# A change to a kernel

A Trainium2 kernel in raw Bass. Each change is traced through the code before it is run; then its result is given, and at the end why.

## The inputs

From the reference program:

~~~python
kernel_name = 'mk_sandwich_d1_jaxref_r8_dd99a0'
~~~

The reference program's inputs, by name, type and shape:

~~~text
L0_attn_hidden_states: float32 [16, 512, 128]
L0_attn_Wq: float32 [128, 1024]
L0_attn_Wk: float32 [128, 256]
L0_attn_Wv: float32 [128, 256]
L0_attn_Wo: float32 [1024, 128]
L0_attn_Wg1: float32 [128, 16]
L0_attn_Wg2: float32 [16, 256]
L0_attn_bg2: float32 [256]
L0_attn_g_norm_weight: float32 [64]
L0_ffn_router_w: float32 [8, 128]
L0_ffn_router_b: float32 [8]
L0_ffn_gate_w: float32 [8, 512, 128]
L0_ffn_up_w: float32 [8, 512, 128]
L0_ffn_down_w: float32 [8, 128, 512]
~~~

## The kernel

This version passes the check below. Parts that the changes do not touch are left out, as marked.

~~~python
from contextlib import ExitStack
import numpy as np
import concourse.bass as bass
from concourse import mybir
P = 128
F32 = mybir.dt.float32
U32 = mybir.dt.uint32
I32 = mybir.dt.int32
BF16 = mybir.dt.bfloat16
ALU = mybir.AluOpType
ACT = mybir.ActivationFunctionType
LOG_EXP = "natural_log_exp_and_others"
SILU = "silu_and_others"
AX = mybir.AxisListType.X
D = 64
C = 64
HID = 128
LOW = 16
PAIRS = 2
R = 4
E = 8
FF = 512
FB = FF // P
ROWS = 256
# ... lines 25 to 28 left out
C_IDENT, C_MASK, C_TRI, C_IOTA = 0, 128, 192, 320
# ... lines 30 to 35 left out
DEEP = 4
ACT_TILES = 6
C_BG = C_PAD + PAD_ROWS
C_GN = C_BG + PAIRS
C_RW = C_GN + 1
C_RB = C_RW + E
C_END = C_RB + E
def build(nc, x, wq, wk, wv, wo, wg, wgate, wup, wdown, consts, out):
    S, L, _ = x.shape
    NC = L // C
    NT = L // P
    T = S * L
    CAP = T + ROWS
    TILES = 2 * T // ROWS + E
    TC = T // P // TJ
    ctx = ExitStack()
    with ctx:
        def sb(name, shape, dt=F32):
            return ctx.enter_context(nc.sbuf_tensor(name, shape, dt))
        def ps(name, shape):
            return ctx.enter_context(nc.psum_tensor(name, shape, F32))
        def sem(name):
            return ctx.enter_context(nc.semaphore(name))
        xs_dram = nc.dram_tensor("expert_rows", (E * CAP + ROWS, XW), F32).ap()
        ys_dram = nc.dram_tensor("expert_out", (2 * T + ROWS, HID), F32).ap()
        x1_dram = nc.dram_tensor("after_attention", (T, HID), F32).ap()
        cst = sb("cst", [P, C_END])
        wq_sb = sb("wq_sb", [P, PAIRS, R, P])
        wk_sb = sb("wk_sb", [P, PAIRS, P])
        wv_sb = sb("wv_sb", [P, 2 * PAIRS * D])
        wo_sb = sb("wo_sb", [P, PAIRS * R, HID])
# ... lines 67 to 71 left out
        wdown_sb = sb("wdown_sb", [P, E, FB, HID])
        ident = cst[:, C_IDENT:C_IDENT + P]
        causal = cst[:, C_MASK:C_MASK + C]
        iota8 = cst[:, C_IOTA:C_IOTA + E]
        bg2_sb = cst[:, C_BG:C_BG + PAIRS]
        gn_sb = cst[:, C_GN:C_GN + 1]
        rw_sb = cst[:, C_RW:C_RW + E]
        rb_sb = cst[:, C_RB:C_RB + E]
        ones_row = cst[:, C_ONES:C_ONES + E]
        in_chunk = sb("in_chunk", [P, L])
        tri = sb("tri", [P, P], BF16)
        ones = sb("ones", [P, P], BF16)
# ... lines 84 to 88 left out
        xnT = sb("xnT", [P, L])
        arena = sb("arena", [P, TC, TJ, HID])
        flat = arena[:].rearrange("p n j h -> p (n j h)")
        def gate_view(n):
            return flat[:, n * PAIRS * L:(n + 1) * PAIRS * L].rearrange("p (a l) -> p a l", a=PAIRS)
        absz, relz, run, rel, grow, shrink = (gate_view(n) for n in range(6))
# ... lines 95 to 106 stand in the diff
        rs = sb("rs", [P, 2, 8])
        last_rows = flat[:, 0:2 * NT * XW].rearrange("p (k t w) -> p k t w", k=2, t=NT)
        on = flat[:, 6 * PAIRS * L:6 * PAIRS * L + 8 * P].rearrange("p (b k v) -> p b k v", b=2, k=4)
        oT = sb("oT", [P, 2, PAIRS * R, 2, C])
# ... lines 111 to 123 left out
        both = sb("both", [P, NT, E], BF16)
# ... lines 125 to 142 left out
        end_i = sb("end_i", [P, E], U32)
        xt = sb("xt", [P, 2, XW])
        tail_next = sb("tail_next", [P, 2, 2])
# ... lines 146 to 152 stand in the diff
        tln = sb("tln", [P, 2, TJ])
        trs = sb("trs", [P, DEEP, TJ])
        tmr = sb("tmr", [P, 2, TJ])
        toff = sb("toff", [P, DEEP, TJ])
# ... lines 157 to 166 stand in the diff
        pW = ps("pW", [P, 512])
        eight = [pA[0][:].rearrange("p a c -> p (a c)"), pA[1][:].rearrange("p a c -> p (a c)"), pJ[0][:], pJ[1][:],
                 pW[:], pT[:], pO[0][:].rearrange("p k v -> p (k v)"), pO[1][:].rearrange("p k v -> p (k v)")]
# ... lines 170 to 177 stand in the diff
            return b if b is not None and b < PAIRS * R else None
        def gate_bank(j, p):
            return pO[p][:].rearrange("p k v -> p (k v)") if at_start(j) else pJ[0][:]
        def state_turn(n):
            c = n // 2 - 1 if n % 2 == 0 and n >= 2 else None
            return c
# ... lines 184 to 202 left out
        kv_in = sem("kv_in")
        q_in = sem("q_in")
        rest_in = sem("rest_in")
# ... lines 206 to 212 stand in the diff
        xr_in = sem("xr_in")
        x1_out = sem("x1_out")
        xn_stat = sem("xn_stat")
        xn_rstd = sem("xn_rstd")
        xn_lnv = sem("xn_lnv")
        xn_ready = sem("xn_ready")
# ... lines 219 to 234 left out
        k_ready = sem("k_ready")
        v_psum = sem("v_psum")
        v_ready = sem("v_ready")
        q_psum = sem("q_psum")
        q_ready = sem("q_ready")
        kJ_psum = sem("kJ_psum")
        kJ_ready = sem("kJ_ready")
        upd_psum = sem("upd_psum")
        raw_ready = sem("raw_ready")
        mid_ready = sem("mid_ready")
        a_psum = sem("a_psum")
        a_ready = sem("a_ready")
# ... lines 247 to 251 left out
        on_ready = sem("on_ready")
        ot_psum = sem("ot_psum")
        ot_ready = sem("ot_ready")
# ... lines 255 to 311 left out
        def at_start(j):
            return isinstance(j, int) and j == 0
        def settle(eng):
            eng.sem_inc(settled, 1)
# ... lines 316 to 319 left out
        def wide(ap, *shape):
            return ap.to_broadcast(list(shape))
# ... lines 322 to 326 left out
        def _(sp):
# ... lines 328 to 330 left out
            sp.dma_start(wq_sb[:], wq).then_inc(q_in, 16)
# ... lines 332 to 396 left out
            for n in range(TC):
                sp.dma_start(ya[n], ysum[0, n]).then_inc(a_in[n], 16)
# ... lines 399 to 402 left out
            for n in range(TC):
# ... lines 404 to 407 left out
                sp.dma_start(ob[n], ya[n]).then_inc(c_out, 16)
            sp.wait_ge(c_out, TC * 16)
        @block.tensor
        def _(pe):
            mm, tr = nc.tensor.matmul, nc.tensor.transpose
            def norm_transposes(j, routed=False):
# ... lines 414 to 416 left out
                for t in range(NT):
                    last = tr(pW[:, t * P:(t + 1) * P], xn[:, t, :], ident)
                last.then_inc(xnT_psum, 1)
# ... lines 420 to 422 left out
            def gate_logits(j, p):
                if p == 0:
                    pe.wait_ge(xnT_ready, j + 1)
                elif not at_start(j):
                    pe.wait_ge(relz_ready, j * 2 + 1)
                mm(gate_bank(j, p), w12_sb[:, p, :], xnT[:], start=True, stop=True).then_inc(z_psum, 1)
            def project_keys(j, routed=False):
                if not at_start(j):
                    pe.wait_ge(relz_ready, j * 2 + 2)
                if not at_start(j):
                    pe.wait_ge(an_ready, j * NT - 2)
                for p in range(PAIRS):
                    if p == 1 and routed:
                        pe.wait_ge(base_ready, FIRST + j - 1)
                    mm(pJ[p][:], wk_sb[:, p, :], xnT[:], start=True, stop=True).then_inc(k_psum, 1)
            def project_values(j):
                if not at_start(j):
                    pe.wait_ge(a_ready, j * NC)
                for g in range(NT // 2):
                    for t in range(2):
# ... lines 443 to 489 stand in the diff
                if c >= 2:
                    pe.wait_ge(on_ready, i * NC + c - 1)
                else:
# ... lines 493 to 505 stand in the diff
                if c > 0:
                    pe.wait_ge(ot_ready, i * NC + c)
                for k in range(4):
                    last = tr(pT[:, k * P:(k + 1) * P], on[:, c % 2, k, :], ident)
                last.then_inc(ot_psum, 1)
            def merge_heads(i, t, more):
                pe.wait_ge(ot_ready, i * NC + 2 * t + 2)
                if t == 1 and more:
                    pe.wait_ge(relz_ready, i * 2 + 4)
                elif t == 2:
                    pe.wait_ge(an_ready, i * NT + 1)
                elif t == 3:
                    pe.wait_ge(an_ready, i * NT + 3)
                elif t == 0 and more:
                    pe.wait_ge(xnT_ready, i + 2)
                elif t == 0:
                    pe.wait_ge(an_ready, i * NT)
                for b in range(PAIRS * R):
                    last = mm(merge_bank[t], oT[:, t % 2, b, :, :].rearrange("p a c -> p (a c)"), wo_sb[:, b, :],
                              start=(b == 0), stop=(b == PAIRS * R - 1))
# ... lines 526 to 537 stand in the diff
                    if c > 0:
                        out_transposes(i, c - 1)
                    if more and c in (2, 3):
# ... lines 541 to 547 left out
            def router_transposes(i, n, rows, tiles=WHOLE):
                pe.wait_ge(x1n_ready, FIRST + i * NT + tiles[-1] + 1)
                for t in tiles:
                    last = tr(pJ[1][:, t * P:(t + 1) * P], rows[:, 0, t, 0:HID], ident)
                last.then_inc(x1nT_psum, 1)
            def logits(n, tiles=WHOLE):
                pe.wait_ge(x1nT_ready, FIRST + n + 1)
                for t in tiles:
                    last = mm(pJ[1][:, t * E:(t + 1) * E], x1nT[:, t, :], rw_sb, start=True, stop=True)
                last.then_inc(logit_psum, 1)
            def ranks(n, tiles=WHOLE):
                pe.wait_ge(both_ready, n + 1)
                for t in tiles:
# ... lines 561 to 563 left out
                    mm(o, tri[:], both[:, t, :], start=(t == tiles[0]), stop=True)
                for u in tiles:
                    last = mm(pJ[1][:, NT * E:(NT + 1) * E], ones[:], both[:, u, :],
                              start=(u == tiles[0]), stop=(u == tiles[-1]))
                last.then_inc(rank_psum, 1)
            def keep_busy(count, bank):
                for n in range(count):
                    mm(bank[:, 0:256], blank[:, 0:P], blank[:], start=True, stop=True)
            pe.wait_ge(blank_made, 1)
            keep_busy(20, pJ[1])
            pe.wait_ge(first_in, 16 * len(FIRST_W))
            gate_weights()
            keep_busy(4, pJ[1])
            norm_transposes(0)
            keep_busy(6, pJ[1])
            pe.wait_ge(w12_ready, 1)
            gate_logits(0, 0)
            gate_logits(0, 1)
            pe.wait_ge(kv_in, 16 * len(KV_W))
            project_keys(0)
# ... lines 584 to 592 stand in the diff
                chunks(i, True, routed)
# ... lines 594 to 602 stand in the diff
            chunks(S - 1, False, True)
            pe.wait_ge(base_ready, FIRST + S - 1)
            router_transposes(S - 1, S - 1, last_rows, HALVES[0])
# ... lines 606 to 613 left out
            def rows_transposed(t):
                pe.wait_ge(xt_in, t * 16 + 16)
                for k in range(2):
                    last = tr(pT[:, k * P:(k + 1) * P], xt[:, k, 0:HID], ident)
                last.then_inc(xt_psum, 1)
            pe.wait_ge(tail_in, 16 * len(BIG))
            pe.wait_ge(counts_ready, 1)
            bank = [pA[0][:].rearrange("p a c -> p (a c)"), pA[1][:].rearrange("p a c -> p (a c)"),
# ... lines 622 to 625 left out
            for e in range(E):
                with pe.Fori(0 if e == 0 else ends[e - 1], ends[e]) as t:
                    pe.wait_ge(xt_ready, t + 1)
                    for f in range(FB):
                        pe.wait_ge(h_ready, FIRST + t * FB)
# ... lines 631 to 635 left out
                    for f in range(FB):
                        pe.wait_ge(h_ready, FIRST + t * FB + f + 1)
                        for k in range(2):
                            last = mm(ybank[k], hT[:, f, k * P:(k + 1) * P], wdown_sb[:, e, f, :],
                                      start=(f == 0), stop=(f == FB - 1))
                    last.then_inc(y_psum, 1)
            halves = [slice(0, W // 2), slice(W // 2, W)]
            def lower_experts(n):
                pe.wait_ge(a_in[n], 16)
                if n == 0:
                    pe.wait_ge(h_ready, FIRST + ends[E - 1] * FB)
# ... lines 647 to 668 left out
        def _(act):
# ... lines 670 to 677 left out
            def norm_T(j):
                act.wait_ge(xnT_psum, j + 1)
                a(xnT[:], pW[:], ACT.Copy).then_inc(xnT_ready, 1)
# ... lines 681 to 703 left out
            def key_decays(j, p):
                act.wait_ge(rel_ready, j * 2 + p + 1)
                a(shrink[:, p, :], rel[:, p, :], ACT.Exp, scale=1.0 / GATE_NORMALIZER).then_inc(decay_ready, 1)
            def query_decays(j, p):
                a(grow[:, p, :], rel[:, p, :], ACT.Exp, scale=-1.0 / GATE_NORMALIZER).then_inc(decay_ready, 1)
            def steps_of(j):
                act.wait_ge(steplog_ready, j + 1)
                a(step[:, :, 0:NC - 1], step_log[:, :, 0:NC - 1], ACT.Exp,
                  scale=-1.0 / GATE_NORMALIZER).then_inc(step_ready, 1)
            def values(j, groups=range(NT // 2)):
                for g in groups:
                    act.wait_ge(v_psum, j * 2 + g + 1)
# ... lines 716 to 731 stand in the diff
                a(sq[:, c % 2, :], pO[c % 2][:].rearrange("p k v -> p (k v)"), ACT.Square)\
                    .then_inc(sq_ready, 1)
            def head_scale(i, c):
                act.wait_ge(ss_ready, i * NC + c + 1)
                a(lnss[:, c % 2, :], ss[:, c % 2, :], ACT.Ln, scale=1.0 / D, bias=eps(C_EPS_HEAD))\
# ... lines 737 to 739 left out
            def out_T(i, c):
                act.wait_ge(ot_psum, i * NC + c + 1)
                a(oT[:, (c // 2) % 2, :, c % 2, :], pT[:].rearrange("p (b c) -> p b c", c=C), ACT.Copy,
                  scale=gn_sb[:, 0:1]).then_inc(ot_ready, 1)
# ... lines 744 to 791 left out
            def router_T(n, tiles=WHOLE):
                act.wait_ge(x1nT_psum, n + 1)
                a(x1nT[:, tiles[0]:tiles[-1] + 1, :].rearrange("p t j -> p (t j)"),
                  pJ[1][:, tiles[0] * P:(tiles[-1] + 1) * P], ACT.Copy).then_inc(x1nT_ready, 1)
# ... lines 796 to 848 left out
            a(xtT[:], pT[:, 0:ROWS], ACT.Copy).then_inc(xt_ready, 1)
            def tile(t):
                for f in range(FB):
                    act.wait_ge(up_psum, t * FB + f + 1)
                    act.wait_ge(h_ready, FIRST + t * FB)
                    a(sil[:, f, :], bank[f][:, 0:ROWS], ACT.Silu).then_inc(silu_ready, 1)
                act.wait_ge(xt_psum, FIRST + t + 2)
                a(xtT[:], pT[:, 0:ROWS], ACT.Copy).then_inc(xt_ready, 1)
# ... lines 857 to 859 left out
                for k in range(2):
                    a(y[:, k, :], pO[k][:, 0, :], ACT.Copy, scale=tail[:, k, 0:1]).then_inc(y_ready, 1)
# ... lines 862 to 886 left out
        def _(dve):
# ... lines 888 to 898 left out
            def gate_scan(j, p):
                dve.wait_ge(gate_ready, j * 2 + p + 1)
                v.tensor_tensor_scan(run[:, p, :], in_chunk[:], relz[:, p, :], 0.0, ALU.mult, ALU.add)\
                    .then_inc(run_ready, 1)
            def gate_steps(j):
                dve.wait_ge(rel_ready, j * 2 + 2)
                mid = C // 2 - 1
                rn = run[:].rearrange("p a (n c) -> p a n c", c=C)
                ln = rel[:].rearrange("p a (n c) -> p a n c", c=C)
                v.tensor_tensor(step_log[:, :, 0:NC - 1], ln[:, :, 0:NC - 1, C - 1], rn[:, :, 1:NC, mid], ALU.add)\
                    .then_inc(steplog_ready, 1)
            def keys(j):
# ... lines 911 to 923 stand in the diff
                v.scalar_tensor_tensor(
                    out=qT[:, b // R, :, b % R, :], in0=four[b % 4].rearrange("p (n c) -> p n c", c=C),
                    scalar=0.0, in1=grow[:, b // R, :].rearrange("p (n c) -> p n c", c=C),
# ... lines 927 to 943 stand in the diff
                    if query_turn(n) is not None:
                        query(j, query_turn(n))
                    if state_turn(n) is not None:
                        state(j, state_turn(n))
# ... lines 948 to 958 stand in the diff
                    .then_inc(ss_ready, 1)
                if c + 2 < NC:
                    mask(i, c + 2)
                if last and c == NC - 1:
                    last_norm(i, HALVES[0])
                dve.wait_ge(rs_ready, i * NC + c + 1)
                v.tensor_tensor(
                    on[:, c % 2, :, :].rearrange("p k (h d) -> p (k h) d", d=D),
                    pO[c % 2][:].rearrange("p k (h d) -> p (k h) d", d=D),
                    wide(rs[:, c % 2, :].unsqueeze(2), P, 8, D), ALU.mult).then_inc(on_ready, 1)
# ... lines 969 to 978 left out
            def merged_apply(i, t):
                dve.wait_ge(w_rstd, i * NT + t + 1)
                dve.wait_ge(x1_ready, FIRST + i * NT)
                v.tensor_scalar(an[:, t, :], merge_bank[t], mv[:, 1, t, 0:1], rstd[:, 1, t:t + 1],
                                ALU.subtract, ALU.mult).then_inc(an_ready, 1)
            def chunks(i, more, routed):
# ... lines 985 to 988 left out
                for c in range(NC):
# ... lines 990 to 1008 left out
                    if more and c == 7:
                        dve.wait_ge(mid_ready, i * (NC - 1) + NC - 1)
# ... lines 1011 to 1027 left out
            def last_residual(t):
# ... lines 1029 to 1033 left out
                v.tensor_tensor(x1[:, t, :], an[:, t, :], xr[:, t, :], ALU.add).then_inc(x1_ready, 1)
            def last_norm(n, tiles):
                dve.wait_ge(r_rstd, n + 1)
                for t in tiles:
                    v.tensor_scalar(last_rows[:, 0, t, 0:HID], x1[:, t, :], mv[:, 2, t, 0:1], rstd[:, 2, t:t + 1],
                                    ALU.subtract, ALU.mult).then_inc(x1n_ready, 1)
            def choose(i, n, tiles=WHOLE):
# ... lines 1041 to 1043 left out
                v.tensor_tensor(logit[:, part, :],
                                pJ[1][:, tiles[0] * E:(tiles[-1] + 1) * E].rearrange("p (t e) -> p t e", e=E),
                                wide(rb_sb.unsqueeze(1), P, m, E), ALU.add).then_inc(logit_ready, 1)
# ... lines 1047 to 1058 left out
                for k in range(2):
                    v.tensor_tensor(pick[:, k, part, :], wide(iota8.unsqueeze(1), P, m, E),
                                    wide(top_f[:, part, k:k + 1], P, m, E), ALU.is_equal).then_inc(pick_ready, 1)
# ... lines 1062 to 1067 left out
            def weigh(n, rows, tiles=WHOLE):
                part = slice(tiles[0], tiles[-1] + 1)
                dve.wait_ge(ediff_ready, n + 1)
                v.tensor_scalar(den[:, part], ediff[:, part], 1.0, None, ALU.add).then_inc(den_ready, 1)
# ... lines 1072 to 1074 left out
                v.tensor_tensor(gts[:, 1, part], gts[:, 0, part], ediff[:, part], ALU.mult).then_inc(g2_ready, 1)
# ... lines 1076 to 1080 left out
                v.tensor_copy(rows[:, :, part, HID], gts[:, :, part]).then_inc(tail_ready, 1)
            def next_goals(n):
                dve.wait_ge(tail_ready, n * 2 + 2)
                v.tensor_scalar(goal[:], goal[:], float(L), None, ALU.add).then_inc(goal_ready, 1)
            def places(n, rows_at, tiles=WHOLE):
# ... lines 1086 to 1089 left out
                v.tensor_tensor(place[:, part, :],
                                pJ[1][:, tiles[0] * E:(tiles[-1] + 1) * E].rearrange("p (t e) -> p t e", e=E),
                                wide(base[:].unsqueeze(1), P, m, E), ALU.add).then_inc(place_ready, 1)
                dve.wait_ge(place_ready, n + 1)
                v.tensor_tensor(base[:], base[:], pJ[1][:, NT * E:(NT + 1) * E], ALU.add).then_inc(base_ready, 1)
                v.tensor_tensor(placed[:, :, part, :], pick[:, :, part, :],
                                wide(place[:, part, :].unsqueeze(1), P, 2, m, E), ALU.mult).then_inc(placed_ready, 1)
                dve.wait_ge(placed_ready, n + 1)
                v.tensor_reduce(rowf[:, :, part], placed[:, :, part, :], AX, ALU.add).then_inc(rowf_ready, 1)
# ... lines 1099 to 1102 left out
            v.tensor_scalar(nbg2_sb[:], bg2_sb, -1.0, None, ALU.mult).then_inc(nbg2_made, 1)
            dve.wait_ge(xn_rstd, 1)
            for t in range(NT):
                v.tensor_scalar(xn[:, t, :], xa[:, t, :], mv[:, 0, t, 0:1], rstd[:, 0, t:t + 1],
                                ALU.subtract, ALU.mult).then_inc(xn_ready, 1)
            dve.wait_ge(w12_psum, 1)
            v.tensor_copy(w12_sb[:].rearrange("k p j -> k (p j)"), pT[:, 0:PAIRS * P]).then_inc(w12_ready, 1)
            v.tensor_copy(tri[:], cst[:, C_TRI:C_TRI + P]).then_inc(const_made, 1)
            v.memset(ones[:], 1.0).then_inc(const_made, 1)
            v.tensor_copy(base[:], cst[:, C_BASE:C_BASE + E]).then_inc(const_made, 1)
            v.tensor_copy(goal[:].rearrange("p k t -> p (k t)"), cst[:, C_GOAL:C_GOAL + 8]).then_inc(const_made, 1)
            dve.wait_ge(zeros_made, 1)
            v.tensor_copy(zeros[:].bitcast(U32)[:, :, HID + 1], cst[:, C_PAD:C_PAD + PAD_ROWS]).then_inc(const_made, 1)
            dve.wait_ge(scan_made, 2)
            mid = C // 2 - 1
            for p in range(PAIRS):
                dve.wait_ge(lz_ready, p + 1)
                dve.wait_ge(relz_ready, p + 1)
                v.tensor_tensor(relz[:, p, :], relz[:, p, :], absz[:, p, :], ALU.add).then_inc(gate_ready, 1)
                gate_scan(0, p)
                dve.wait_ge(run_ready, p + 1)
                r3 = run[:, p, :].rearrange("p (n c) -> p n c", c=C)
# ... lines 1125 to 1131 stand in the diff
            def turn(i, routed):
                chunks(i, True, routed)
                keys(i + 1)
# ... lines 1135 to 1170 left out
            with dve.Fori(0, total) as t:
                for f in range(FB):
                    dve.wait_ge(silu_ready, t * FB + f + 1)
# ... lines 1174 to 1183 left out
            def row_stats(n):
                for half in range(2):
                    dve.wait_ge(c_sum, 2 * n + half + 1)
# ... lines 1187 to 1193 left out
            def normalise(n):
                dve.wait_ge(c_rstd, n + 1)
                dve.wait_ge(c_norm, n * ACT_TILES + ACT_TILES - NT)
                for j in range(ACT_TILES, TJ):
                    v.tensor_scalar(ya[n][:, j * HID:(j + 1) * HID], sum_of(n, j), tmv[:, n % DEEP, j, 0:1],
                                    trs[:, n % DEEP, j:j + 1], ALU.subtract, ALU.mult).then_inc(c_norm_v, 1)
# ... lines 1200 to 1208 left out
            for half in (1, 0):
                cols = slice(half * W // 2, half * W // 2 + W // 2)
                dve.wait_ge(c_norm, n * ACT_TILES + (ACT_TILES - NT if half else ACT_TILES))
                dve.wait_ge(c_norm_v, (n + 1) * (TJ - ACT_TILES))
                v.tensor_tensor(ya[n][:, cols], ya[n][:, cols], rest[:, cols], ALU.add).then_inc(c_last, 1)
        @block.gpsimd
        def _(pool):
            g = nc.gpsimd
            def norm_apply(j):
# ... lines 1218 to 1222 left out
                for t in range(NT):
                    g.tensor_scalar(xn[:, t, :], xa[:, t, :], mv[:, 0, t, 0:1], rstd[:, 0, t:t + 1],
                                    ALU.subtract, ALU.mult).then_inc(xn_ready, 1)
            def gate_sum(j, p):
# ... lines 1227 to 1230 left out
                g.tensor_tensor(relz[:, p, :], relz[:, p, :], absz[:, p, :], ALU.add).then_inc(gate_ready, 1)
            def gate_relative(j, p):
                pool.wait_ge(run_ready, j * 2 + p + 1)
                settle(pool)
                if not at_start(j):
                    pool.wait_ge(decay_ready, j * 4 - 2 + 2 * p)
                    settle(pool)
                mid = C // 2 - 1
                r3 = run[:, p, :].rearrange("p (n c) -> p n c", c=C)
                g.tensor_tensor(rel[:, p, :].rearrange("p (n c) -> p n c", c=C), r3,
                                wide(r3[:, :, mid:mid + 1], P, NC, C), ALU.subtract).then_inc(rel_ready, 1)
            def router_norm(i):
                pool.wait_ge(r_rstd, i + 1)
                settle(pool)
                for t in range(NT):
                    g.tensor_scalar(x1n[:, 0, t, 0:HID], x1[:, t, :], mv[:, 2, t, 0:1], rstd[:, 2, t:t + 1],
                                    ALU.subtract, ALU.mult).then_inc(x1n_ready, 1)
            def mids(j, merging=None):
                pool.wait_ge(step_ready, j + 1)
                settle(pool)
# ... lines 1251 to 1258 stand in the diff
                pool.wait_ge(an_ready, i * NT + t + 1)
                settle(pool)
# ... lines 1261 to 1267 left out
                g.tensor_tensor(x1[:, t, :], an[:, t, :], xr[:, t, :], ALU.add).then_inc(x1_ready, 1)
# ... lines 1269 to 1274 left out
            def scatter(i):
# ... lines 1276 to 1279 left out
                for t in range(NT):
                    for k in range(2):
                        g.indirect_dma_start(out=xs_dram, in_=x1n[:, k, t, :], in_offset=None,
                                             out_offset=bass.IndirectOffsetOnAxis(ap=rowi[:, k, t:t + 1], axis=0))\
                            .then_inc(scattered, 16)
            def scatter_last(n, tiles):
# ... lines 1286 to 1291 left out
                for t in tiles:
                    for k in range(2):
                        g.indirect_dma_start(out=xs_dram, in_=last_rows[:, k, t, :], in_offset=None,
                                             out_offset=bass.IndirectOffsetOnAxis(ap=last_rowi[:, k, t:t + 1], axis=0))\
# ... lines 1296 to 1299 left out
            g.memset(blank[:], 0.0).then_inc(blank_made, 1)
            g.memset(in_chunk[:], 1.0).then_inc(scan_made, 1)
# ... lines 1302 to 1310 stand in the diff
                    norm_apply(i + 1)
                if routed:
# ... lines 1313 to 1347 left out
            def offsets(n):
# ... lines 1349 to 1357 left out
                g.tensor_scalar(toff[:, n % DEEP, :], tmr[:, n % 2, :], -1.0, None, ALU.mult).then_inc(c_off, 1)
            def residuals(n):
                for half in (1, 0):
                    cols = slice(half * W // 2, half * W // 2 + W // 2)
                    pool.wait_ge(c_norm, n * ACT_TILES + (ACT_TILES - NT if half else ACT_TILES))
# ... lines 1363 to 1375 left out
def kernel(**inputs):
    import concourse.bacc as _bacc
    from concourse.bass_utils import run_bass_kernel_spmd as _run
    g = {n.removeprefix("L0_"): np.asarray(a) for n, a in inputs.items()}
    x = np.ascontiguousarray(g["attn_hidden_states"])
    cap = x.shape[0] * x.shape[1] + ROWS
    c = np.zeros((P, C_END), np.float32)
    c[:, C_IDENT:C_IDENT + P] = np.eye(P)
    c[:, C_MASK:C_MASK + C] = np.tile(np.triu(np.ones((C, C))), (2, 1))
    c[:, C_TRI:C_TRI + P] = np.triu(np.ones((P, P)), 1)
    c[:, C_IOTA:C_IOTA + E] = np.arange(E)
    c[:, C_EPS_HEAD] = D * NORM_EPS
    c[:, C_EPS_LN] = LN_EPS
    c[:, C_BASE:C_BASE + E] = np.arange(E) * cap
    c[:, C_ONES:C_ONES + E] = 1
    tokens = x.shape[0] * x.shape[1]
    c[:, C_GOAL:C_GOAL + 8] = np.arange(P)[:, None] + np.tile(np.arange(4) * P, 2)
    c[:, C_PAD:C_PAD + PAD_ROWS] = 2 * tokens + np.arange(P * PAD_ROWS).reshape(P, PAD_ROWS) % ROWS
    c[:, C_BG:C_BG + PAIRS] = g["attn_bg2"].reshape(PAIRS, P).T
    c[:, C_GN] = np.concatenate([g["attn_g_norm_weight"]] * 2)
    c[:, C_RW:C_RW + E] = g["ffn_router_w"].T
    c[:, C_RB:C_RB + E] = g["ffn_router_b"].reshape(1, E)
    arrays = {
        "x": x,
        "wq": g["attn_Wq"].reshape(HID, PAIRS, 2, R, D).transpose(0, 1, 3, 2, 4).reshape(HID, PAIRS, R, P),
        "wk": g["attn_Wk"].reshape(HID, PAIRS, P),
        "wv": g["attn_Wv"],
        "wo": g["attn_Wo"].reshape(PAIRS, 2, R, D, HID).transpose(1, 3, 0, 2, 4).reshape(P, PAIRS * R, HID),
        "wg": np.concatenate([g["attn_Wg1"].T, g["attn_Wg2"]], axis=1),
        "wgate": g["ffn_gate_w"].transpose(2, 0, 1),
        "wup": g["ffn_up_w"].transpose(2, 0, 1),
        "wdown": g["ffn_down_w"].reshape(E, HID, FB, P).transpose(3, 0, 2, 1),
        "consts": c,
    }
    arrays = {n: np.ascontiguousarray(a) for n, a in arrays.items()}
# ... lines 1411 to 1416 left out
~~~

## The check

Each version is built for the chip and then run in the instruction-level simulator with its race detector on. The run must end, and the outputs must be finite and agree with the reference within bounds. A version can fail by a data race, a semaphore race, a deadlock, NaN or inf, wrong values, a read of memory that it has not written, or a refusal by the build. The simulator fills memory that was never written with NaN and refuses most reads of bytes that still belong to an earlier tile.

## Change 1, to the kernel above

~~~diff
--- before.py
+++ after.py
@@ -95,12 +95,12 @@
         step_log = sb("step_log", [P, PAIRS, NC])
         step = sb("step", [P, PAIRS, NC])
         qT = sb("qT", [P, PAIRS, NC, R, C])
-        kT = sb("kT", [P, PAIRS, NC, P])
-        kJ = sb("kJ", [P, NC, PAIRS, P])
-        vJ = sb("vJ", [P, NC, PAIRS, P])
-        S_raw = sb("S_raw", [P, 2, PAIRS, P])
+        kT = sb("kT", [P, NC, PAIRS, C])
+        kJ = sb("kJ", [P, NC, P])
+        vJ = sb("vJ", [P, NC, 2, P])
+        S_raw = sb("S_raw", [P, 2, PAIRS, D])
         S_mid = sb("S_mid", [P, NC, PAIRS, P])
-        aT = sb("aT", [P, 2, PAIRS, R * C])
+        aT = sb("aT", [P, 2, 2, R * C])
         sq = sb("sq", [P, 2, 512])
         ss = sb("ss", [P, 2, 8])
         lnss = sb("lnss", [P, 2, 8])
@@ -146,7 +146,7 @@
         tail = sb("tail", [P, 2, 2])
         xtT = sb("xtT", [P, ROWS])
         y = sb("y", [P, 2, HID])
-        sil = kJ[:].rearrange("p n a j -> p (n a j)")[:, 0:FB * ROWS].rearrange("p (f n) -> p f n", f=FB)
+        sil = kJ[:].rearrange("p n j -> p (n j)").rearrange("p (f n) -> p f n", f=FB)
         hT = vJ[:].rearrange("p n a j -> p (n a j)")[:, 0:FB * ROWS].rearrange("p (f n) -> p f n", f=FB)
         tst = sb("tst", [P, 2, TJ, 6])
         tmv = sb("tmv", [P, DEEP, TJ, 2])
@@ -157,10 +157,11 @@
         W = TJ * HID
         def pieces(*homes):
             return [home[:, k * W:(k + 1) * W] for home in homes for k in range(home.shape[1] // W)]
-        ya = pieces(qT[:].rearrange("p a n r c -> p (a n r c)"), kT[:].rearrange("p a n j -> p (a n j)"),
-                    S_mid[:].rearrange("p n a j -> p (n a j)"))
+        ya = pieces(qT[:].rearrange("p a n r c -> p (a n r c)"), kT[:].rearrange("p n a j -> p (n a j)"),
+                    aT[:].rearrange("p n a j -> p (n a j)"), S_mid[:].rearrange("p n a j -> p (n a j)"))
         yb = pieces(wgate_sb[:].rearrange("p e f -> p (e f)"), wup_sb[:].rearrange("p e f -> p (e f)"))
-        pA = [ps(f"pA{n}", [P, PAIRS, R * C]) for n in range(2)]
+        pS = ps("pA", [P, 2, PAIRS * R * C])
+        pA = [pS[:, n, :].rearrange("p (a c) -> p a c", a=PAIRS) for n in range(2)]
         pO = [ps(f"pO{n}", [P, 4, P]) for n in range(2)]
         pJ = [ps(f"pJ{n}", [P, 512]) for n in range(2)]
         pT = ps("pT", [P, 512])
@@ -170,8 +171,9 @@
         def sum_of(n, j):
             return eight[n % DEEP * 2 + j // NT][:, j % NT * HID:(j % NT + 1) * HID]
         four = [pA[0][:].rearrange("p a c -> p (a c)"), pA[1][:].rearrange("p a c -> p (a c)"), pJ[0][:], pJ[1][:]]
-        key_bank = [pO[0][:].rearrange("p k v -> p (k v)"), pO[1][:].rearrange("p k v -> p (k v)"), pT[:]]
-        key_bank.append(pJ[0][:])
+        key_bank = [pO[0][:].rearrange("p k v -> p (k v)"), pO[1][:].rearrange("p k v -> p (k v)")]
+        state_bank = [pT[:], pO[0][:].rearrange("p k v -> p (k v)")]
+        UPTO = [4, NC - 1]
         merge_bank = [pW[:, 0:HID], pJ[0][:, 0:HID], pW[:, 0:HID], pW[:, 0:HID]]
         def query_turn(n):
             b = n if n < 2 else 1 + n // 2 if n % 2 else None
@@ -206,7 +208,7 @@
         nbg2_made = sem("nbg2_made")
         scan_made = sem("scan_made")
         blank_made = sem("blank_made")
-        kT_zero = sem("kT_zero")
+        S_zero = sem("S_zero")
         zeros_made = sem("zeros_made")
         const_made = sem("const_made")
         xa_in = sem("xa_in")
@@ -443,47 +445,47 @@
                         last = mm(pA[g][:, t, :], xnT[:, (2 * g + t) * P:(2 * g + t + 1) * P], wv_sb[:],
                                   start=True, stop=True)
                     last.then_inc(v_psum, 1)
-            def key_transposes(j, groups):
-                for p in range(PAIRS):
-                    pe.wait_ge(k_ready, j * 4 + 2 * p + 2)
-                    for g in groups:
-                        if p == 0 and g < 3 and not at_start(j):
-                            pe.wait_ge(*((on_ready, j * NC), (on_ready, j * NC), (ot_ready, j * NC))[g])
-                        for c in range(2 * g, min(2 * g + 2, NC - 1)):
-                            last = tr(key_bank[g][:, ((c % 2) * 2 + p) * P:((c % 2) * 2 + p + 1) * P],
-                                      kT[:, p, c, :], ident)
-                        if p == PAIRS - 1:
-                            last.then_inc(kJ_psum, 1)
-            def project_queries_and_states(j, turns=range(2 * PAIRS * R)):
-                for n in turns:
-                    b = query_turn(n)
-                    if b is not None:
-                        if b < 2:
-                            pe.wait_ge(v_ready, j * 8 + 4 * b + 4)
-                        elif b < 4:
-                            pe.wait_ge(k_ready, j * 4 + 2 * b - 2)
-                            if b == 2:
-                                pe.wait_ge(kJ_ready, j * 4 + 4)
-                        else:
-                            pe.wait_ge(q_ready, j * 8 + b - 3)
-                        mm(four[b % 4][:], wq_sb[:, b // R, b % R, :], xnT[:],
-                           start=True, stop=True).then_inc(q_psum, 1)
-                    c = state_turn(n)
-                    if c is not None:
-                        pe.wait_ge(kJ_ready, j * 4 + (4 if c < 2 else c // 2 + 1))
-                        if c >= 2:
-                            pe.wait_ge(raw_ready, j * (NC - 1) + c - 1)
-                        for p in range(PAIRS):
-                            last = mm(pO[c % 2][:, p, :], kJ[:, c, p, :], vJ[:, c, p, :], start=True, stop=True)
+            def key_transposes(j):
+                pe.wait_ge(k_ready, j * 2 + 2)
+                for c in range(NC - 1):
+                    last = tr(key_bank[c // 4][:, c % 4 * P:(c % 4 + 1) * P],
+                              kT[:, c, :, :].rearrange("p a c -> p (a c)"), ident)
+                    if c + 1 in UPTO:
+                        last.then_inc(kJ_psum, 1)
+            def project_queries(j, turns=range(PAIRS * R)):
+                for b in turns:
+                    if b < 2:
+                        pe.wait_ge(v_ready, j * 8 + 4 * b + 4)
+                    elif b < 4:
+                        pe.wait_ge(k_ready, j * 2 + b - 1)
+                    else:
+                        pe.wait_ge(q_ready, j * 8 + b - 3)
+                    mm(four[b % 4][:], wq_sb[:, b // R, b % R, :], xnT[:],
+                       start=True, stop=True).then_inc(q_psum, 1)
+                    if b == 1:
+                        state_updates(j)
+            def state_updates(j):
+                for c in range(NC - 1):
+                    if c in (0, UPTO[0]):
+                        pe.wait_ge(kJ_ready, j * 2 + 1 + (c > 0))
+                        settle(pe)
+                    for h in range(2):
+                        last = mm(state_bank[c // 4][h * D:(h + 1) * D, c % 4 * P:(c % 4 + 1) * P],
+                                  kJ[:, c, h * D:(h + 1) * D], vJ[:, c, h, :], start=True, stop=True)
+                    if c + 1 in UPTO:
                         last.then_inc(upd_psum, 1)
             def scores(i, c):
                 if c >= 2:
-                    pe.wait_ge(a_ready, i * NC + c - 1)
-                for p in range(PAIRS):
-                    if c < 2:
-                        pe.wait_ge(q_ready, i * 8 + (8 if p == 1 else 5 + c))
-                    last = mm(pA[c % 2][:, p, :], kT[:, p, c, :],
-                              qT[:, p, c, :, :].rearrange("p r c -> p (r c)"), start=True, stop=True)
+                    pe.wait_ge(a_ready, i * NC + c)
+                else:
+                    pe.wait_ge(q_ready, i * 8 + 8)
+                settle(pe)
+                for n in (c, c + 1):
+                    for p in range(PAIRS):
+                        for h in range(2):
+                            rows = slice(h * D, h * D + D)
+                            last = mm(pS[p * C:(p + 1) * C, h, n % 2 * R * C:(n % 2 + 1) * R * C], kT[rows, n, p, :],
+                                      qT[rows, p, n, :, :].rearrange("p r c -> p (r c)"), start=True, stop=True)
                 last.then_inc(a_psum, 1)
             def outputs(i, c):
                 pe.wait_ge(a_ready, i * NC + c + 1)
@@ -493,13 +495,17 @@
                     pe.wait_ge(raw_ready, i * (NC - 1) + NC - 1)
                 if c > 0:
                     pe.wait_ge(mid_ready, i * (NC - 1) + c)
+                o = pO[c % 2][:].rearrange("t (p g) (h v) -> t g h p v", p=PAIRS, h=2)
+                for h in range(2):
+                    for g in range(2):
+                        last = mm(o[:, g, h, :, :], aT[:, c % 2, h, g * P:(g + 1) * P], vJ[:, c, h, :],
+                                  start=(h == 0 and g == 0), stop=(c == 0), skip_group_check=True)
                 for p in range(PAIRS):
-                    for h in range(2):
-                        o = pO[c % 2][:, 2 * p + h, :]
-                        last = mm(o, aT[:, c % 2, p, h * P:(h + 1) * P], vJ[:, c, p, :], start=True, stop=(c == 0))
+                    for g in range(2):
                         if c > 0:
-                            last = mm(o, qT[:, p, c, 2 * h:2 * h + 2, :].rearrange("p r c -> p (r c)"),
-                                      S_mid[:, c, p, :], start=False, stop=True)
+                            last = mm(pO[c % 2][:, 2 * p + g, :],
+                                      qT[:, p, c, 2 * g:2 * g + 2, :].rearrange("p r c -> p (r c)"),
+                                      S_mid[:, c, p, :], start=False, stop=True, skip_group_check=True)
                 last.then_inc(o_psum, 1)
             def out_transposes(i, c):
                 pe.wait_ge(on_ready, i * NC + c + 1)
@@ -526,12 +532,11 @@
                 last.then_inc(w_psum, 1)
             def chunks(i, more, routed):
                 scores(i, 0)
-                scores(i, 1)
                 for c in range(NC):
                     outputs(i, c)
                     if more and c == 2:
                         norm_transposes(i + 1, routed)
-                    if c + 2 < NC:
+                    if c % 2 == 0 and c + 2 < NC:
                         scores(i, c + 2)
                     if c in (3, 5, 7):
                         merge_heads(i, (c - 3) // 2, more)
@@ -584,9 +589,9 @@
             project_values(0)
             keep_busy(24, pW)
             pe.wait_ge(q_in, 16)
-            project_queries_and_states(0, range(0, 1))
-            key_transposes(0, range(NC // 2))
-            project_queries_and_states(0, range(1, 2 * PAIRS * R))
+            project_queries(0, range(0, 1))
+            key_transposes(0)
+            project_queries(0, range(1, PAIRS * R))
             pe.wait_ge(rest_in, 16 * len(REST_W))
             pe.wait_ge(const_made, 5)
             def turn(i, routed):
@@ -594,9 +599,9 @@
                 project_keys(i + 1, routed)
                 out_transposes(i, NC - 1)
                 project_values(i + 1)
-                key_transposes(i + 1, range(NC // 2))
+                key_transposes(i + 1)
                 merge_heads(i, NT - 1, True)
-                project_queries_and_states(i + 1)
+                project_queries(i + 1)
             turn(0, False)
             with pe.Fori(1, S - 1) as i:
                 turn(i, True)
@@ -716,16 +721,16 @@
                     tiles = vJ[:, 4 * g:4 * g + 4, :, :].rearrange("p (t o) q d -> p t o q d", o=2)
                     for odd in range(2):
                         came = slice(odd * C, odd * C + C)
-                        for half in range(2):
-                            goes = slice(half * D, half * D + D)
-                            a(tiles[goes, :, odd, :, half * D:half * D + D],
-                              pA[g][came, :, :].rearrange("p t (q h d) -> p t q h d", h=2, d=D)[:, :, :, half, :],
+                        for p in range(PAIRS):
+                            goes = slice(p * C, p * C + C)
+                            a(tiles[goes, :, odd, :, p * D:p * D + D],
+                              pA[g][came, :, :].rearrange("p t (q h d) -> p t q h d", h=2, d=D)[:, :, p, :, :],
                               ACT.Copy).then_inc(v_ready, 1)
             def keys(j):
-                for g in range(NC // 2):
-                    act.wait_ge(kJ_psum, j * 4 + g + 1)
-                    n = min(2, NC - 1 - 2 * g)
-                    a(kJ[:, 2 * g:2 * g + n, :, :].rearrange("p c q j -> p (c q j)"), key_bank[g][:, 0:n * 2 * P],
+                for g in range(2):
+                    act.wait_ge(kJ_psum, j * 2 + g + 1)
+                    n = UPTO[g] - 4 * g
+                    a(kJ[:, 4 * g:4 * g + n, :].rearrange("p c j -> p (c j)"), key_bank[g][:, 0:n * P],
                       ACT.Copy).then_inc(kJ_ready, 1)
             def squares(i, c):
                 act.wait_ge(o_psum, i * NC + c + 1)
@@ -911,13 +916,10 @@
                 for p in range(PAIRS):
                     dve.wait_ge(decay_ready, j * 4 + 2 * p + 1)
                     dve.wait_ge(k_psum, j * 2 + p + 1)
-                    for half in range(2):
-                        rows = slice(half * D, half * D + D)
-                        v.scalar_tensor_tensor(
-                            out=kT[rows, p, :, half * C:half * C + C],
-                            in0=pJ[p][rows, :].rearrange("p (n c) -> p n c", c=C), scalar=0.0,
-                            in1=shrink[rows, p, :].rearrange("p (n c) -> p n c", c=C),
-                            op0=ALU.max, op1=ALU.mult).then_inc(k_ready, 1)
+                    v.scalar_tensor_tensor(
+                        out=kT[:, :, p, :], in0=pJ[p][:].rearrange("p (n c) -> p n c", c=C), scalar=0.0,
+                        in1=shrink[:, p, :].rearrange("p (n c) -> p n c", c=C),
+                        op0=ALU.max, op1=ALU.mult).then_inc(k_ready, 1)
             def query(j, b):
                 dve.wait_ge(decay_ready, j * 4 + 4)
                 dve.wait_ge(q_psum, j * 8 + b + 1)
@@ -927,17 +929,18 @@
                     op0=ALU.max, op1=ALU.mult).then_inc(q_ready, 1)
             def state(j, c):
                 dve.wait_ge(step_ready, j + 1)
-                dve.wait_ge(upd_psum, j * (NC - 1) + c + 1)
+                dve.wait_ge(upd_psum, j * 2 + c // 4 + 1)
+                came = state_bank[c // 4][:, c % 4 * P:(c % 4 + 1) * P].rearrange("p (a v) -> p a v", a=PAIRS)
                 if c >= 2:
                     dve.wait_ge(mid_ready, j * (NC - 1) + c - 1)
                 if c == 0:
-                    v.tensor_copy(S_raw[:, 0, :, :], pO[0][:, 0:PAIRS, :]).then_inc(raw_ready, 1)
+                    v.tensor_copy(S_raw[:, 0, :, :], came).then_inc(raw_ready, 1)
                 else:
                     dve.wait_ge(raw_ready, j * (NC - 1) + c)
                     for p in range(PAIRS):
                         ins = v.scalar_tensor_tensor(
                             out=S_raw[:, c % 2, p, :], in0=S_raw[:, (c - 1) % 2, p, :],
-                            scalar=step[:, p, c - 1:c], in1=pO[c % 2][:, p, :], op0=ALU.mult, op1=ALU.add)
+                            scalar=step[:, p, c - 1:c], in1=came[:, p, :], op0=ALU.mult, op1=ALU.add)
                     ins.then_inc(raw_ready, 1)
             def queries_and_states(j, merging):
                 for n in range(2 * PAIRS * R):
@@ -948,11 +951,12 @@
                     if n == 1 and merging is not None:
                         merged(merging, NT - 1)
             def mask(i, c):
-                dve.wait_ge(a_psum, i * NC + c + 1)
+                dve.wait_ge(a_psum, i * (NC // 2) + c // 2 + 1)
+                half = slice(c % 2 * R * C, (c % 2 + 1) * R * C)
                 v.tensor_tensor(
-                    aT[:, c % 2, :, :].rearrange("p a (r c) -> p (a r) c", c=C),
-                    pA[c % 2][:].rearrange("p a (r c) -> p (a r) c", c=C),
-                    wide(causal.unsqueeze(1), P, PAIRS * R, C), ALU.mult).then_inc(a_ready, 1)
+                    aT[:, c % 2, :, :].rearrange("p h (r c) -> p h r c", c=C),
+                    pS[:, :, half].rearrange("p h (r c) -> p h r c", c=C),
+                    wide(causal.unsqueeze(1).unsqueeze(1), P, 2, R, C), ALU.mult).then_inc(a_ready, 1)
             def head_norm(i, c, last=False):
                 dve.wait_ge(sq_ready, i * NC + c + 1)
                 v.tensor_reduce(ss[:, c % 2, :], sq[:, c % 2, :].rearrange("p (n d) -> p n d", d=D), AX, ALU.add)\
@@ -1125,7 +1129,6 @@
                 v.tensor_tensor(rel[:, p, :].rearrange("p (n c) -> p n c", c=C), r3,
                                 wide(r3[:, :, mid:mid + 1], P, NC, C), ALU.subtract).then_inc(rel_ready, 1)
             gate_steps(0)
-            dve.wait_ge(kT_zero, 1)
             keys(0)
             queries_and_states(0, None)
             dve.wait_ge(rest_in, 16 * len(REST_W))
@@ -1251,8 +1254,11 @@
                 for c in range(NC - 1):
                     pool.wait_ge(raw_ready, j * (NC - 1) + c + 1)
                     settle(pool)
-                    g.tensor_tensor(S_mid[:, c + 1, :, :], S_raw[:, c % 2, :, :],
-                                    wide(step[:, :, c:c + 1], P, PAIRS, P), ALU.mult).then_inc(mid_ready, 1)
+                    for h in range(2):
+                        rows = slice(h * D, h * D + D)
+                        last = g.tensor_tensor(S_mid[rows, c + 1, :, rows], S_raw[rows, c % 2, :, :],
+                                               wide(step[rows, :, c:c + 1], D, PAIRS, D), ALU.mult)
+                    last.then_inc(mid_ready, 1)
                     if c == 1 and merging is not None:
                         residual(merging, NT - 1)
             def residual(i, t):
@@ -1302,9 +1308,11 @@
             pool.wait_ge(scan_made, 1)
             settle(pool)
             g.memset(in_chunk[:].rearrange("p (n c) -> p n c", c=C)[:, :, 0:1], 0.0).then_inc(scan_made, 1)
-            g.memset(kT[:], 0.0).then_inc(kT_zero, 1)
+            g.memset(S_mid[:], 0.0).then_inc(S_zero, 1)
             g.memset(vJ[:], 0.0).then_inc(vJ_zero, 1)
             g.memset(zeros[:], 0.0).then_inc(zeros_made, 1)
+            pool.wait_ge(S_zero, 1)
+            settle(pool)
             mids(0)
             def turn(i, routed, more):
                 if more:
~~~

### Trace

1. Hunks in order. The 512-column banks give L=512, NC=8, NT=4; `sum_of` spans two banks of NT, so TJ=8 and W=1024.
- `kT` [P,8,2,64], `kJ` [P,8,128], `S_raw` [P,2,2,64]; `vJ` and `aT` keep their size, with the third axis now h.
- `sil` becomes all of `kJ`.
- `ya` gains `aT`; `pA[0..1]` become views of the two-bank `pS`.
- `key_bank` = pO0, pO1; `state_bank` = pT, pO0; `UPTO` = [4,7].
- `kT_zero` becomes `S_zero`.
- PE transposes, queries, states, scores: new counts of `k_ready`, `kJ_psum`, `kJ_ready`, `upd_psum`, `a_psum`; `on_ready`/`ot_ready` waits removed; `settle(pe)` added.
- `outputs`: strided output, one `start`.
- `chunks` and the PE call sites.
- ACT `values`, `keys`; DVE `keys`, `state`, `mask`; the `kT_zero` wait removed.
- Pool `mids` split by h; `S_mid` memset.

2. Aliases. `sil` needs 4×256=1024 and `kJ` has 8×128=1024. `ya` had 4+2+2=8 pieces; now qT 4, kT 1, aT 1, S_mid 2, again 8. The waits before the DMA into `ya[5]` (`aT`) are left out. SBUF shrinks; PSUM stays at 2+2+2+1+1=8 banks.

3. Removed waits in `key_transposes`. Can pO0 or pO1 be overwritten while chunk 6 or 7 is still read? In `turn`, `out_transposes(i, NC - 1)` comes earlier and waits `on_ready` ≥ 8i+8 = j·NC, the removed value. The `squares` read precedes it through `sq_ready`, `ss_ready`, `rs_ready`. For j=0, `k_ready` ≥ 2 follows the decays derived from the gate logits in pO; ACT's read of those logits is left out. pT is no longer a key bank, and neither is pJ0, so the dropped `kJ_ready` wait at b=2 guarded nothing that remains.

4. Counts per sequence. `k_ready` gets 2: the transposes wait 2j+2, b=2 waits 2j+1 (pJ0 read), b=3 waits 2j+2. `kJ_psum` rises after c=3 and c=6; ACT waits 2j+1 and 2j+2 and copies n=4, then n=3 slots. `kJ_ready` is waited at 2j+1 (c=0) and 2j+2 (c=4). `upd_psum` gets 2; `state` waits 2j+1 for c≤3 and 2j+2 for c=4..6. `a_psum` gets 4 (c=0,2,4,6); `mask` waits 4i+1, 4i+1, 4i+2, up to 4i+4 for c=7. Every printed wait is reachable.

5. State banks. Is pT free? `out_T(i,7)` reads it, and `merge_heads(i, 3)` waits `ot_ready` ≥ 8i+8 before `project_queries(i + 1)`; at j=0 `w12_ready` covers it. pO0 is rewritten at c=4 only after `kJ_ready` ≥ 2j+2, so ACT's copy has ended. `vJ` is complete, since b=1 waits `v_ready` ≥ 8j+8 just before `state_updates`. DVE reads pT while PE writes pO0, a different bank. `outputs(i,0)` waits `raw_ready` ≥ 7i+7 before writing pO0, and `out_transposes(i,0)` follows it, so pT is covered too.

6. State values. Transposing `kT[:, c]` [(h d),(p key)] gives `kJ` [(p key),(h d)]. `values` writes `tiles[goes, :, odd, :, p*D:...]` from `[:, :, p, :, :]`, both [64,2,2,64], so `vJ[:, c, h]` is block-diagonal in p over the memset zeros. The product is [d,(p v)] on partitions h·64, which matches `came` and `step[:, p, c-1:c]`. Each matmul has `start=True` and nothing accumulates.

7. Scores. K=64, M=64, N=256. The Trainium skill, PSUM, warns that two row tiles must not write one bank together. Here h=0 (rows 0–63) writes `pS[:,0]` and h=1 writes `pS[:,1]`; the two p are column tiles on disjoint partitions, which is allowed. A call rewrites both halves of both banks, so it needs both previous masks done: c=2 waits `a_ready` ≥ 8i+2 (masks 0,1), c=4 waits 8i+4, c=6 waits 8i+6. c=0 waits `q_ready` ≥ 8i+8, covering queries 4 and 5 held in these banks. `project_values` waits all 8 masks. `kT` is written whole by `keys`, so it needs no zero fill.

8. A cycle in `chunks`? `scores(2)` follows `outputs(0)` and needs mask 1; masks 0 and 1 are issued in left-out lines, and `head_norm` issues only c+2. `scores(4)` needs mask 3 from `head_norm(1)`, which needs `outputs(1)` and `a_psum` 4i+2, both earlier on PE. `scores(6)` repeats the pattern with mask 5. On DVE, `state(0)` at n=2 needs only PE work up to b=1, and b=4 needs query 0 from n=0. No loop of waits forms.

9. `mask`. It reads [128,2,4,64] from PSUM across two banks, with one PSUM input only; `causal` is tiled twice over partitions, matching (p,key). Its write to `aT[:, c % 2]` follows `sq_ready` of chunk c−2, hence that chunk's `o_psum`.

10. `outputs`. `o[:, g, h]` addresses slot 2p+g, columns h·64..h·64+63. By the same PSUM page, the first `start` clears the written-bits of the bank on all four quadrants, and a strided write sets only its own columns. The other three matmuls hit disjoint, cleared columns and overwrite; together the four fill 512 columns. The `S_mid` matmuls then add. The layout (2p+g, (h v)) equals the old one, so `wo` and the head norm still fit. The Trainium skill does not say how `skip_group_check` or a 3-D output against a 2-D moving operand is built.

11. `mids`. `S_mid[rows, c+1, :, rows]` is [64,2,64], both inputs start on the same partition, all in SBUF. The off-diagonal blocks come from the memset, ordered by `pool.wait_ge(S_zero, 1)`; `S_mid[:, 0]` is unread by `outputs`. Only the h=1 instruction raises `mid_ready`: is h=0 finished then? The Trainium skill, GPSIMD Engine Reference, says cores run unsynchronised but each takes the next instruction after its share of the last, and completion needs all eight, idle ones included. Cores 0–3 therefore finish h=0 first. The two instructions touch disjoint partitions. `state` waits `mid_ready` ≥ 7j+c−1 before reusing an `S_raw` slot.

12. `settle(pe)` increments `settled`; no printed line waits on it, and it signals no data.

13. Weighing. No fault follows from the printed lines. The riskiest new accesses are the transposes into pO0/pO1, closed by `pe.wait_ge(on_ready, i * NC + c + 1)` in `out_transposes`, and the state writes into pT, closed by the `ot_ready` wait of `merge_heads`. The remaining doubts, in order, are a build refusal of the tiled fp32 or strided matmuls, a race report on the h=0 Pool write, and stale counts in left-out lines. The version is expected to pass.

Verdict before the run: it passes the check (chance of passing: 66 in 100).

### Result

The version failed with a data race.

~~~text
RaceCondition: Serialization hazard (Pool instruction with Q7 core 0 reading SBUF partitions 64-79 then Pool instruction with Q7 core 4 reading SBUF partitions 64-79): the earlier instruction is Pool instruction #25 and engine Pool is only synchronized with Pool instructions through #21 when the current instruction issues; two Q7 cores both reading, or both writing, the same 16 SBUF partitions at the same time can corrupt data and hang the Pool engine (seen on trn2 hardware). Make the Pool engine wait for the earlier instruction's completion before it issues the current one.
Earlier instruction:
I-4196 :  PL TensorTensor out=[dt.float32@S_mid_set+132928:[[2048, 64], [128, 2], [1, 64]]] in=[dt.float32@S_raw_set+16384:[[256, 64], [1, 128]], dt.float32@step_set+1030:[[16, 64], [8, 2], [0, 64]]] op=AluOpType.mult  update:S[mid_ready]++1
Current instruction:
I-4201 :  PL TensorScalarPtr out=[dt.float32@xn_set:[[512, 128], [1, 128]]] in=[dt.float32@xa_set:[[512, 128], [1, 128]], dt.float32@mv_set:[[24, 128], [1, 1]], dt.float32@rstd_set:[[12, 128], [1, 1]]] op0=AluOpType.subtract reverse0=False op1=AluOpType.mult reverse1=False apply_transpose=False is_tensor_scalar_addr=False is_scalar_tensor_tensor=False is_tensor_tensor_scan=False negate_second_output=False  update:S[xn_ready]++1
~~~

## Trying a fix

The message pairs the h=1 `S_mid` product of `mids(0)`, c=6 (I-4196, #25; 132928 = 64·2048 + 7·256 + 64), with a full-height `xn` instruction of `norm_apply` (I-4201). Q7 cores count from the start partition, so core 0 serves 64-79 in the former and core 4 in the latter. `state` for c=6 waits only `mid_ready` ≥ 5, raised by #21, so `raw_ready` proves no more. The new `rows` split at partition 64 set this off; step 11 compared only the two halves. A repair that keeps the split must separate split from full-height instructions in both directions: after the loop, around `residual(merging, NT - 1)`, and likely at entry, where earlier residuals, called in left-out lines, may still run. Waits there keep the block layout.

~~~diff
--- before.py
+++ after.py
@@ -1250,4 +1250,7 @@
                                     ALU.subtract, ALU.mult).then_inc(x1n_ready, 1)
             def mids(j, merging=None):
+                if merging is not None:
+                    pool.wait_ge(x1_ready, FIRST + merging * NT + NT - 1)
+                    settle(pool)
                 pool.wait_ge(step_ready, j + 1)
                 settle(pool)
@@ -1261,5 +1264,11 @@
                     last.then_inc(mid_ready, 1)
                     if c == 1 and merging is not None:
+                        pool.wait_ge(mid_ready, j * (NC - 1) + c + 1)
+                        settle(pool)
                         residual(merging, NT - 1)
+                        pool.wait_ge(x1_ready, FIRST + merging * NT + NT)
+                        settle(pool)
+                pool.wait_ge(mid_ready, j * (NC - 1) + NC - 1)
+                settle(pool)
             def residual(i, t):
                 pool.wait_ge(an_ready, i * NT + t + 1)
~~~

The final wait reaches 7 for j=0, so #25 is complete before `norm_apply` issues. The waits around `residual` close the same exchange of cores in both directions, and `step_ready` orders `gate_relative` before the split. Each wait counts Pool's own earlier increments, so no cycle should arise. The new risk is the entry count, which supposes that residuals 0 to 2 precede `mids`; another full-height instruction in left-out lines, or a second fault hidden so far, also remains possible. Chance of passing: 77 in 100.

The patched version failed with a data race.

~~~text
RaceCondition: Serialization hazard (Pool instruction with Q7 core 4 reading SBUF partitions 64-79 then Pool instruction with Q7 core 0 reading SBUF partitions 64-79): the earlier instruction completes at semaphore $216 >= 128 and engine Pool has only waited for $216 >= 0 when the current instruction issues; two Q7 cores both reading, or both writing, the same 16 SBUF partitions at the same time can corrupt data and hang the Pool engine (seen on trn2 hardware). Make the Pool engine wait for the earlier instruction's completion before it issues the current one.
Earlier instruction:
[cut]
~~~

### A second try, on top of the first

The first fault is gone; another that it hid now shows, in the other direction: core 4, then core 0, on 64-79. The message is cut before both instructions. The later one starts at partition 64, as only the h=1 products of `mids` do in the printed Pool code. A completion at 128 fits `scatter`: NT·2 = 8 indirect DMAs, each adding 16 to `scattered`, the last reaching 128 for the first item. Pool has waited for 0 of them. The earlier instruction is thus likely that DMA, issued by Pool in left-out lines before `mids`; the compute waits added first cannot cover it. A repair that keeps the split must await all eight. A wait at the end of `scatter` does so wherever the call stands, whereas one in `mids` would depend on an unprinted order.

~~~diff
--- before.py
+++ after.py
@@ -1298,4 +1298,6 @@
                                              out_offset=bass.IndirectOffsetOnAxis(ap=rowi[:, k, t:t + 1], axis=0))\
                             .then_inc(scattered, 16)
+                pool.wait_ge(scattered, i * (NT * 32) + NT * 32)
+                settle(pool)
             def scatter_last(n, tiles):
                 pool.wait_ge(tail_ready, (S - 1 + n) * 2 + 2)
~~~

After item 0 the wait asks for 128, the count in the message, so the eight DMAs are complete before any split product issues. The DMAs are already issued, so waiting closes no cycle if `scatter` receives the item number. That argument stands in left-out lines; a turn number there would ask for 256 too early and deadlock. A second Pool DMA or full-height instruction before `mids` is the other risk, since the message is cut. Chance of passing: 74 in 100.

The patched version passed the check.

The run confirms that the waits in `mids` and `scatter` suffice for the check; the patched version was not run on a chip. They cure both hazards by real completions and keep the split. The end of `scatter` was a guess at left-out lines, and the first try's entry wait was never tested alone. "Before any split product issues" is too wide: `mids(0)` precedes the turns. Pool gives up overlap with its scatters; a wait before the next split product could stand instead.

## Why change 1 failed

The rule comes from the messages: two Q7 cores that both read, or both write, the same 16 SBUF partitions at once can corrupt data and hang Pool. Before the change, the `S_mid[:, c + 1, :, :]` product spanned all 128 partitions, like the other printed Pool compute instructions, so each core kept its own 16 and no wait on Pool's own completions was needed for this.

The second run adds that the rule holds in the other order too, full height first and the split product second. There the earlier instruction is complete only at its full semaphore count, which fits a Pool DMA of `scatter`. The message is cut before it names either instruction, so this is inferred from the count of 128 and from the pass once Pool waits on `scattered`.

The message cites trn2 hardware, so on a chip the overlap can corrupt data or hang Pool (not run).

The trace in hindsight. Step 11 stopped short. Its answer for the pair holds: "Cores 0–3 therefore finish h=0 first", and the two instructions do touch disjoint partitions. It never asked which core serves which partitions once an instruction starts at partition 64, and it compared only the h=0 and h=1 pair. No step looked past the end of `mids(0)`, where `turn` begins with `norm_apply(i + 1)`, or back at full-height Pool work still running when `mids` starts. The printed `S_mid[rows, c + 1, :, rows]` was the first printed Pool operand offset in partitions, and the change added no Pool wait on `mid_ready` after it. The page cited in step 11 warns that consecutive Pool instructions are no barrier, which called for leaving the question open. Step 13's "The version is expected to pass" was false. So was its "The riskiest new accesses are the transposes into pO0/pO1", since the h=1 Pool product carried the fault. The doubt it named, "a race report on the h=0 Pool write", had the wrong instruction and the wrong mechanism. The patched version keeps that write and passes. The counts of steps 2 and 4 to 7 hold on recount.

To carry over. When a change moves the start partition of a GpSimd operand, find the Pool instructions before and after it in which another Q7 core serves the same 16 partitions, Pool-issued DMAs included, across function and loop ends. Where both read or both write those partitions, check that Pool's waits prove the earlier one complete before the later one issues; two reads of different tensors count.
